# A change to a kernel

A Trainium2 kernel in raw Bass. Each change is traced through the code before it is run; then its result is given, and at the end why.

## The inputs

The reference program's inputs, by name, type and shape:

~~~text
x: float32 [2, 2048, 512]
ctx_1024: float32 [2, 77, 512]
L0_xattn_sa_wq: float32 [512, 512]
L0_xattn_sa_wk: float32 [512, 512]
L0_xattn_sa_wv: float32 [512, 512]
L0_xattn_sa_wo: float32 [512, 512]
L0_xattn_ca_wq: float32 [512, 512]
L0_xattn_ca_wk: float32 [512, 512]
L0_xattn_ca_wv: float32 [512, 512]
L0_xattn_ca_wo: float32 [512, 512]
L0_xattn_g_sa: float32 [512]
L0_xattn_b_sa: float32 [512]
L0_xattn_g_qca: float32 [512]
L0_xattn_b_qca: float32 [512]
L0_xattn_g_kca: float32 [512]
L0_xattn_b_kca: float32 [512]
L0_xattn_g_vca: float32 [512]
L0_xattn_b_vca: float32 [512]
L0_xattn_g_out: float32 [512]
L0_xattn_b_out: float32 [512]
L0_xattn_ffn_w1: float32 [2048, 512]
L0_xattn_ffn_b1: float32 [2048]
L0_xattn_ffn_w2: float32 [512, 2048]
L0_xattn_ffn_b2: float32 [512]
L1_xattn_W_qkv: float32 [1536, 512]
L1_xattn_b_qkv: float32 [1536]
L1_xattn_W_o: float32 [512, 512]
L1_xattn_b_o: float32 [512]
L1_xattn_ln_gamma: float32 [512]
L1_xattn_ln_beta: float32 [512]
~~~

## The kernel

This version passes the check below. Parts that the changes do not touch are left out, as marked.

~~~python
from contextlib import ExitStack
import concourse.bass as bass
from concourse import mybir
F32 = mybir.dt.float32
F32R = mybir.dt.float32r
ALU = mybir.AluOpType
ACT = mybir.ActivationFunctionType
AX = mybir.AxisListType
P = 128
BATCH, SEQ, D = 2, 2048, 512
CTX = 77
HEADS, DH = 16, 32
DFF = 4 * D
KC = D // P
GROUP = P // DH
CHUNK = 512
TILES = CHUNK // P
CHUNKS = SEQ // CHUNK
KT = SEQ // P
BANKS = 8
EPS = 1e-5
SCALE = float(DH) ** -0.5
STREAMS = range(BATCH)
class Tally:
    def __init__(self, sem, per, credit=False, ahead=0):
        self.sem, self.per, self.start = sem, per, per if credit else ahead
        self.given = per - ahead if credit else 0
    def at(self, it, k):
        return it * self.per + (k + self.start)
class Chain:
    def __init__(self, eng, tally, it):
        self.eng, self.tally, self.it, self.n = eng, tally, it, 0
    def link(self, ins):
        self.n += 1
        return ins.then_inc(self.tally.sem, 1)
    def settle(self, alone=None):
        value = self.tally.at(self.it, self.n)
        if alone:
            alone.wait(self.eng, self.tally.sem, value)
        else:
            self.eng.wait_ge(self.tally.sem, value)
    def end(self):
        assert self.n == self.tally.per, (self.n, self.tally.per)
class Alone:
    def __init__(self, sem):
        self.sem = sem
    def wait(self, eng, sem, value):
        eng.wait_ge(sem, value)
        eng.sem_inc(self.sem, 1)
class Ring:
# ... lines 51 to 55 left out
    def bank(self, e):
        return e % self.banks
    def free(self, it, e):
        back = e - self.banks
        r = self.readers[back]
        n = self.readers[:back % len(self.readers)].count(r) + 1 - (self.tallies[r].per if back < 0 else 0)
        return self.tallies[r].sem, self.tallies[r].at(it, n)
def split_product(pe, out, pairs):
    n = len(pairs)
    for i, ((ah, al), (bh, bl)) in enumerate(pairs):
        pe.matmul(out, ah, bh, start=(i == 0), stop=False)
        pe.matmul(out, ah, bl, start=False, stop=False)
        last = pe.matmul(out, al, bh, start=False, stop=(i == n - 1))
    return last
def transposes(pe, bank, src, kc, ident):
    for t in range(TILES):
        last = pe.transpose(bank[:, t * P:(t + 1) * P], src[:, t, kc * P:(kc + 1) * P], ident)
    return last
LN_STEPS = 3 * TILES
def make_constants(nc, ctx):
    ident = ctx.enter_context(nc.sbuf_tensor("ident", [P, P], F32))
    ones = ctx.enter_context(nc.sbuf_tensor("ones", [P, DH], F32))
    minus_half = ctx.enter_context(nc.sbuf_tensor("minus_half", [P, TILES], F32))
    made = ctx.enter_context(nc.semaphore("constants_made"))
    with nc.Block() as block:
        @block.gpsimd
        def _(pool):
            pool.memset(ones[:], 1.0).then_inc(made, 1)
            pool.memset(minus_half[:], -0.5).then_inc(made, 1)
            pool.memset(ident[:], 0.0).then_inc(made, 1)
            pool.wait_ge(made, 3)
            pool.affine_select(out=ident[:], in_=ident[:], compare_op=ALU.not_equal, fill=1.0, base=0,
                               pattern=[[-1, P]], channel_multiplier=1).then_inc(made, 1)
            pool.wait_ge(made, 4)
    sp_alone = Alone(ctx.enter_context(nc.semaphore("sync_waits")))
    dve_alone = Alone(ctx.enter_context(nc.semaphore("vector_waits")))
    return ident, ones, minus_half, sp_alone, dve_alone
def split_weights(nc, name, jobs, raw):
    with ExitStack() as ctx:
        loaded = [ctx.enter_context(nc.semaphore(f"{name}_w_loaded{i}")) for i in range(2)]
        hi_made = ctx.enter_context(nc.semaphore(f"{name}_w_hi"))
        lo_made = ctx.enter_context(nc.semaphore(f"{name}_w_lo"))
        block = ctx.enter_context(nc.Block())
        @block.sync
        def _(sp):
            for n, (src, hi, lo) in enumerate(jobs):
                if n >= 2:
                    sp.wait_ge(lo_made, n - 1)
                sp.dma_start(raw[n % 2][:], src).then_inc(loaded[n % 2], 16)
        @block.scalar
        def _(act):
            for n, (src, hi, lo) in enumerate(jobs):
                act.wait_ge(loaded[n % 2], 16 * (n // 2 + 1))
                act.activation(hi, raw[n % 2][:], ACT.Copy).then_inc(hi_made, 1)
        @block.vector
        def _(dve):
            for n, (src, hi, lo) in enumerate(jobs):
                dve.wait_ge(hi_made, n + 1)
                dve.tensor_tensor(lo, raw[n % 2][:], hi.bitcast(F32), ALU.subtract).then_inc(lo_made, 1)
            dve.wait_ge(lo_made, len(jobs))
def rows_of(a, t=TILES):
    return a.rearrange("(t p) n -> p t n", p=P)
def load_broadcast(eng, dst, src, sem):
    return eng.dma_start(dst, src.rearrange("(a n) -> a n", a=1).to_broadcast(list(dst.shape))).then_inc(sem, 16)
def project_qkv(nc, const, x, wq, wk, wv, gain_d, bias_d, scratch):
    ident, ones, minus_half, sp_alone, dve_alone = const
    xn_d, q_hi_d, q_lo_d, k_hi_d, k_lo_d, v_d = scratch
# ... lines 123 to 130 stand in the diff
        xn = [sb(f"xn{s}", [P, TILES, D]) for s in STREAMS]
        xT = [[sb(f"xT{p}{s}", [P, KC, CHUNK], F32R) for p in ("hi", "lo")] for s in STREAMS]
        stage = [{n: [sb(f"{n}T{p}{s}", [P, KC, CHUNK], F32R) for p in ("hi", "lo")] for n in "qk"} for s in STREAMS]
        vst = [sb(f"v{s}", [P, TILES, D]) for s in STREAMS]
# ... lines 135 to 272 stand in the diff
def self_attention(nc, const, scratch, oT_d):
    ident, ones, minus_half, sp_alone, dve_alone = const
    xn_d, q_hi_d, q_lo_d, k_hi_d, k_lo_d, v_d = scratch
    STACK = 3 * DH
    ROWS = STACK + 2
    STEPS = BATCH * CHUNKS
    GROUPS = HEADS // GROUP
    QBUF, PBUF = 4, 4
    UNITS = TILES * GROUP * CHUNKS
    ALL_UNITS = UNITS + 1
    UB, SB = 3, 3
    UNIT_BANKS, SCORE_BANKS, O_BANK, L_BANK = 0, UB, UB + SB, UB + SB + 1
    DIRECT = (2, 5, 8, 11, 14)
    ADDED = [kt for kt in range(KT) if kt not in DIRECT]
    ADDS = len(ADDED) - 1
    NO_UNITS, TURN_AT = 2, 12
    SLOTS = [4 * (kt != NO_UNITS) + (kt - 1 in DIRECT) for kt in range(KT)]
    EARLY = ALL_UNITS - sum(SLOTS[:TURN_AT + 1])
    assert sum(SLOTS) == ALL_UNITS
    SUMS_AT = sum(SLOTS[:NO_UNITS]) - 1
    with ExitStack() as ctx:
        def sb(name, shape, dt=F32):
            return ctx.enter_context(nc.sbuf_tensor("b_" + name, shape, dt))
        def tally(name, per, credit=False):
            return Tally(ctx.enter_context(nc.semaphore("b_" + name)), per, credit)
        kst = [sb(f"k_stack{b}", [ROWS, GROUP, SEQ], F32R) for b in STREAMS]
        qst = [sb(f"q_stack{i}", [ROWS, GROUP, CHUNK], F32R) for i in range(QBUF)]
        vt = [sb(f"v{b}", [P, KT, P]) for b in STREAMS]
        probs = [sb(f"probs{i}", [P, GROUP, CHUNK]) for i in range(PBUF)]
        part_max = [sb(f"part_max{i}", [P, TILES * GROUP, CHUNKS]) for i in range(2)]
        neg_max = [sb(f"neg_max{i}", [P, TILES * GROUP]) for i in range(2)]
        row_hi = [sb(f"row_hi{i}", [GROUP, CHUNK], F32R) for i in range(2)]
        row_lo = [sb(f"row_lo{i}", [GROUP, CHUNK], F32R) for i in range(2)]
        added = [sb(f"added{i}", [P, GROUP, CHUNK]) for i in range(2)]
        o_sb = [sb(f"o{i}", [P, CHUNK]) for i in range(2)]
        inv = [sb(f"inv{i}", [P, CHUNK]) for i in range(2)]
        psum = ctx.enter_context(nc.psum_tensor("b_psum", [P, BANKS, 512], F32))
        k_loaded = [tally(f"k_loaded{b}", 64) for b in STREAMS]
        q_loaded = [tally(f"q_loaded{i}", 48 * STEPS // QBUF) for i in range(QBUF)]
        rows_loaded = [tally(f"rows_loaded{i}", 32 * STEPS // QBUF) for i in range(QBUF)]
# ... lines 313 to 326 left out
        ones_made = ctx.enter_context(nc.semaphore("b_ones_made"))
# ... lines 328 to 333 left out
        def same_bank_before(n):
            per = STEPS * ALL_UNITS
# ... lines 336 to 338 left out
        def _(pool):
            for b in STREAMS:
                pool.memset(kst[b][STACK:ROWS].bitcast(F32), 1.0).then_inc(ones_made, 1)
            pool.sem_inc(adds.sem, adds.given)
            def body(it):
                for q in range(STEPS):
                    for i, kt in enumerate(ADDED):
                        if i == 0:
                            continue
                        n, total = q * KT + kt, added[q % 2][:]
                        pool.wait_ge(exped.sem, exped.at(it, GROUP * (n + 1)))
                        if i == 1:
                            pool.wait_ge(l_done.sem, l_done.at(it, q - 1))
                            before = probs[(q * KT + ADDED[0]) % PBUF][:]
                        else:
                            pool.wait_ge(adds.sem, adds.at(it, q * ADDS + i - 1))
                            before = total
                        pool.tensor_tensor(total, before, probs[n % PBUF][:], ALU.add).then_inc(adds.sem, 1)
# ... lines 357 to 360 left out
        def _(sp):
            sp.sem_inc(pv_done.sem, pv_done.per)
            sp.sem_inc(l_done.sem, l_done.per)
            for i in range(2):
                sp.sem_inc(o_stored[i].sem, o_stored[i].per)
# ... lines 366 to 376 left out
            def send_rows(it, q):
                sp_alone.wait(sp, rows_made.sem, rows_made.at(it, q + 1))
# ... lines 379 to 381 left out
            def store_o(it, q):
                sp_alone.wait(sp, o_made.sem, o_made.at(it, q + 1))
                sp.dma_start(oT_d[bass.ds(it * P, P), tokens(q):tokens(q) + CHUNK], o_sb[q % 2][:]).then_inc(
                    o_stored[q % 2].sem, 16)
            def body(it, last):
                for q in range(STEPS):
                    if q == 0:
                        sp_alone.wait(sp, pv_done.sem, pv_done.at(it, 0))
                        load_k(it, 1)
                    if q == CHUNKS and not last:
                        sp_alone.wait(sp, pv_done.sem, pv_done.at(it, CHUNKS * KT))
                        load_k(it + 1, 0)
                    if q + 2 < STEPS or not last:
                        sp_alone.wait(sp, pv_done.sem, pv_done.at(it, (q - 1) * KT))
                        load_q(*((it, q + 2) if q + 2 < STEPS else (it + 1, q + 2 - STEPS)))
                    if q >= 1:
                        store_o(it, q - 1)
                    if q + 1 < STEPS:
                        send_rows(it, q + 1)
                    elif not last:
                        send_rows(it + 1, 0)
                store_o(it, STEPS - 1)
# ... lines 404 to 413 left out
        def _(pe):
# ... lines 415 to 433 left out
            def body(it, last_group):
                pending = None
                for q in range(STEPS):
                    todo = iter(units_of(q, last_group))
                    def units(n):
                        for _ in range(n):
                            step, u = next(todo, (0, None))
# ... lines 441 to 493 left out
        def _(act):
# ... lines 495 to 500 left out
            def body(it):
                for q in range(STEPS):
                    for kt in range(KT):
                        n = q * KT + kt
                        act.wait_ge(pv_done.sem, pv_done.at(it, n - PBUF + 1))
                        if (kt - PBUF) % KT in ADDED:
                            step, which = (q if kt >= PBUF else q - 1), ADDED.index((kt - PBUF) % KT)
                            act.wait_ge(adds.sem, adds.at(it, step * ADDS + max(which, 1)))
                        for h in range(GROUP):
                            act.wait_ge(scored.sem, scored.at(it, GROUP * n + h + 1))
                            act.activation(probs[n % PBUF][:, h, :], psum[:, SCORE_BANKS + (GROUP * n + h) % SB, :],
                                           ACT.Exp, scale=SCALE).then_inc(exped.sem, 1)
                        if kt == 0 and q >= 1:
                            copy_o(it, q - 1)
                copy_o(it, STEPS - 1)
# ... lines 516 to 519 left out
        def _(dve):
# ... lines 521 to 548 left out
            def body(it, last):
                for q in range(STEPS):
                    todo = units_of(q, last)
                    for step, u in todo[:SUMS_AT]:
                        unit(it, step, u)
                    if q >= 1:
                        finish_o(it, q - 1)
                    for step, u in todo[SUMS_AT:]:
                        unit(it, step, u)
                finish_o(it, STEPS - 1)
# ... lines 559 to 563 left out
def context_keys(nc, const, name, ctx_d, wk_d, wv_d, norms, biases, kblk, values):
    ident, ones, minus_half, sp_alone, dve_alone = const
    with ExitStack() as ctx:
        def sb(n, shape, dt=F32):
            return ctx.enter_context(nc.sbuf_tensor(f"{name}_{n}", shape, dt))
        def sem(n):
            return ctx.enter_context(nc.semaphore(f"{name}_{n}"))
        rows = sb("ctx", [CTX, BATCH, D])
        w = [sb("wk", [P, KC, D]), sb("wv", [P, KC, D])]
        xT = [sb("kin_T", [P, KC, BATCH * CTX]), sb("vin_T", [P, KC, BATCH * CTX])]
# ... lines 574 to 577 left out
        stats, mv = sb("stats", [CTX, BATCH, 6]), sb("mv", [CTX, BATCH, 2])
        veps, rstd = sb("veps", [CTX, BATCH]), sb("rstd", [CTX, BATCH])
        psum = ctx.enter_context(nc.psum_tensor(f"{name}_psum", [P, BANKS, 512], F32))
        loaded, zeroed, veps_made, rstd_made = sem("loaded"), sem("zeroed"), sem("veps_made"), sem("rstd_made")
        steps, normed, filled, emptied = sem("vector_steps"), sem("normed"), sem("filled"), sem("emptied")
# ... lines 583 to 585 left out
        def _(sp):
            sp.dma_start(rows[:], ctx_d.rearrange("(b n) d -> n b d", b=BATCH)).then_inc(loaded, 16)
            for i, d in enumerate((wk_d, wv_d)):
                sp.dma_start(w[i][:], d.rearrange("(c p) n -> p c n", p=P)).then_inc(loaded, 16)
# ... lines 590 to 593 left out
            if biases:
                sp.dma_start(kbias[:], biases[0]).then_inc(loaded, 16)
                load_broadcast(sp, vbias[:], biases[1], loaded)
        @block.gpsimd
        def _(pool):
            pool.memset(kblk[:], 0.0).then_inc(zeroed, 1)
            if norms:
                pool.wait_ge(veps_made, 1)
                pool.tensor_tensor(rstd[:], veps[:], minus_half[0:CTX, 0:BATCH], ALU.pow).then_inc(rstd_made, 1)
        @block.vector
        def _(dve):
            chain = Chain(dve, Tally(steps, 0), 0)
            dve.wait_ge(loaded, 16 * LOADS)
            if norms:
# ... lines 608 to 613 left out
                dve.tensor_scalar(veps[:], mv[:, :, 1], EPS, None, ALU.add).then_inc(veps_made, 1)
# ... lines 615 to 619 left out
                dve.wait_ge(rstd_made, 1)
                for i in range(2):
                    for b in range(BATCH):
                        dve.scalar_tensor_tensor(y[i][:, b, :], y[i][:, b, :], rstd[:, b:b + 1], gb[i][1][:],
                                                 ALU.mult, ALU.add).then_inc(normed, 1)
            for i in range(2):
                for c in range(KC):
                    dve.wait_ge(filled, i * KC + c + 1)
                    dve.tensor_copy(xT[i][:, c, :], psum[:, i * KC + c, 0:BATCH * CTX]).then_inc(emptied, 1)
            dve.wait_ge(zeroed, 1)
            for c in range(KC):
                dve.wait_ge(filled, 2 * KC + c + 1)
                for h in range(GROUP):
                    r = slice(h * DH, (h + 1) * DH)
                    out = kblk[r, :, c, h * CTX:(h + 1) * CTX]
                    src = psum[r, c, 0:BATCH * CTX].rearrange("p (b n) -> p b n", b=BATCH)
                    if biases:
                        dve.tensor_scalar(out, src, kbias[r, c:c + 1], None, ALU.add).then_inc(emptied, 1)
                    else:
                        dve.tensor_copy(out, src).then_inc(emptied, 1)
            for b in range(BATCH):
                dve.wait_ge(filled, 3 * KC + b + 1)
                src = psum[0:CTX, KC + b, :]
                if biases:
                    dve.tensor_tensor(values[:, b, :], src, vbias[:], ALU.add).then_inc(emptied, 1)
                else:
                    dve.tensor_copy(values[:, b, :], src).then_inc(emptied, 1)
            dve.wait_ge(emptied, 2 * KC + KC * GROUP + BATCH)
        @block.tensor
        def _(pe):
            pe.wait_ge(loaded, 16 * LOADS)
            if norms:
                pe.wait_ge(normed, 2 * BATCH)
            for i in range(2):
                for c in range(KC):
# ... lines 655 to 657 left out
                    last.then_inc(filled, 1)
            pe.wait_ge(emptied, 2 * KC)
            for c in range(KC):
                for k in range(KC):
                    last = pe.matmul(psum[:, c, 0:BATCH * CTX], w[0][:, k, c * P:(c + 1) * P], xT[0][:, k, :],
                                     start=(k == 0), stop=(k == KC - 1))
                last.then_inc(filled, 1)
            for b in range(BATCH):
                for k in range(KC):
                    last = pe.matmul(psum[0:CTX, KC + b, :], xT[1][:, k, b * CTX:(b + 1) * CTX], w[1][:, k, :],
                                     start=(k == 0), stop=(k == KC - 1))
                last.then_inc(filled, 1)
def attention_order(first):
    tiles = BATCH * TILES
    places = {}
    def put(slot, place, steps):
        places.setdefault((slot, place), []).extend(steps)
    def steps(kind, ahead, s, which):
        return [(kind, ahead, s, j) for j in which]
    def projected(ahead, s, t):
        return [("out0", ahead, s, t)] + ([("n2", ahead, s, t - 1)] if t else []) + [("n1", ahead, s, t)]
    if first:
        put(4, 0, [("split", 1, 0, 0)])
        put(5, 0, projected(1, 0, 0))
        put(5, 1, projected(1, 0, 1))
        put(6, 0, projected(1, 0, 2))
        put(6, 1, projected(1, 0, 3) + [("split", 1, 1, 0), ("n2", 1, 0, 3)])
        put(7, 0, steps("turn", 1, 0, (0, 1)))
        put(7, 1, steps("turn", 1, 0, (2, 3)))
        put(8, 0, steps("q", 1, 0, (0, 1)))
        put(8, 1, steps("q", 1, 0, (2, 3)))
        put(9, 0, projected(1, 1, 0))
        put(9, 1, projected(1, 1, 1))
        put(10, 0, projected(1, 1, 2))
        put(10, 1, projected(1, 1, 3) + [("n2", 1, 1, 3)])
        put(0, 0, steps("turn", 0, 1, range(KC)))
        put(1, 0, steps("q", 0, 1, (0,)))
        put(2, 0, steps("q", 0, 1, (1,)))
        put(3, 0, steps("q", 0, 1, (2,)))
        put(3, 1, steps("q", 0, 1, (3,)))
    else:
        for ahead, s, turn, q in ((0, 1, 10, (0, 0, 1, 2)), (1, 0, 4, (5, 6, 8, 9))):
# ... lines 700 to 706 stand in the diff
            return [(kind, tile, g) for g in groups] if 0 <= tile < tiles else []
        if not first and i in (2, 2 + TILES):
            order.append(("residual", (i - 2) // TILES, 0))
        order += at("soft", i - 1) + at("scores", i) + ([] if first else at("n2", i - 4))
        order += at("pT", i - 2, (0, 1)) + at("out", i - 3) + at("pT", i - 2, (2,)) + places.get((i, 0), [])
        order += at("pT", i - 2, (3,)) + at("exp", i) + places.get((i, 1), []) + at("pv", i - 2)
    return order
def cross_attention(nc, const, name, first, x_d, out_d, oT_d, wo0_d, wq_d, wo_d, vectors, q_bias_d, kblk, values):
    ident, ones, minus_half, sp_alone, dve_alone = const
    GW = GROUP * CTX
    N = BATCH * TILES
    with ExitStack() as ctx:
        def sb(n, shape, dt=F32):
            return ctx.enter_context(nc.sbuf_tensor(f"{name}_{n}", shape, dt))
        def tally(n, per, credit=False):
            return Tally(ctx.enter_context(nc.semaphore(f"{name}_{n}")), per, credit)
        weights = ([("wo0", wo0_d)] if first else []) + [("wq", wq_d), ("wo", wo_d)]
        w = {n: (sb(n + "_hi", [P, KC, D], F32R), sb(n + "_lo", [P, KC, D], F32R)) for n, _ in weights}
        vec = [sb(f"vec{i}", [P, D]) for i in range(len(vectors))]
        q_bias = None if first else sb("q_bias", [P, KC])
        oT = sb("oT", [P, KC, CHUNK]) if first else None
        xin = sb("xin", [P, TILES, D]) if first else None
        x = [sb(f"x{s}", [P, TILES, D]) for s in STREAMS]
        xT = [[sb(f"xT{p}{s}", [P, KC, CHUNK], F32R) for p in ("hi", "lo")] for s in STREAMS]
        qT = [sb(f"qT{s}", [P, KC, CHUNK]) for s in STREAMS]
        probs = [sb(f"probs{i}", [P, HEADS, CTX]) for i in range(3)]
        pT = sb("pT", [CTX, HEADS, P])
        o2T = [[sb(f"o2T{p}{i}", [P, KC, P], F32R) for p in ("hi", "lo")] for i in range(2)]
        y = [sb(f"y{s}", [P, TILES, D]) for s in STREAMS]
        row_max = sb("row_max", [P, HEADS])
        row_sum, row_inv = ([sb(f"{n}{i}", [P, HEADS]) for i in range(2)] for n in ("row_sum", "row_inv"))
        stats, mv = sb("stats", [P, TILES, 6]), sb("mv", [P, TILES, 2])
        veps, rstd = sb("veps", [P, TILES]), sb("rstd", [P, TILES])
        psum = ctx.enter_context(nc.psum_tensor(f"{name}_psum", [P, BANKS, 512], F32))
        RING = 2
        PREP_BANKS, ATT_BANKS, S_BANK = 0, RING, 2 * RING
        split_weights(nc, name, [(d.rearrange("(c p) n -> p c n", p=P), w[n][0][:], w[n][1][:]) for n, d in weights], qT)
        order = attention_order(first)
        prep = [(kind, s, j) for s in STREAMS for kind in (("out0",) if first else ()) + ("turn", "q")
                for j in range(4)]
# ... lines 747 to 754 left out
        def was_read(it, e):
            events, readers, read = (prep, prep_readers, prep_read) if e in prep else (att, att_readers, att_read)
# ... lines 757 to 766 left out
        veps_made, rstd_made, normed = tally("veps_made", N), tally("rstd_made", N), tally("normed", N)
# ... lines 768 to 771 left out
        stored = [tally(f"stored{s}", 16, True) for s in STREAMS]
        params = ctx.enter_context(nc.semaphore(f"{name}_params"))
# ... lines 774 to 787 left out
        def run(eng, prepare, attend):
            for kind, _, s, j in start:
                prepare(0, kind, s, j)
            def body(it, last):
                for e in order:
                    if is_prep(e):
                        kind, ahead, s, j = e
                        if not (last and ahead):
                            prepare(it + 1 if ahead else it, kind, s, j)
                    else:
                        attend(it, *e)
# ... lines 799 to 802 left out
        def _(sp):
            for s in STREAMS:
                sp.sem_inc(stored[s].sem, stored[s].per)
            for v, d in zip(vec, vectors):
                load_broadcast(sp, v[:], d, params)
            if not first:
                sp.dma_start(q_bias[:], q_bias_d).then_inc(params, 16)
            def tokens(it, s):
                return bass.ds(it * CHUNK + s * SEQ, CHUNK)
            def load_oT(it, s, wait=True):
                if wait:
                    sp_alone.wait(sp, oT_lo.sem, oT_lo.at(it, s))
                sp.dma_start(oT[:], oT_d[:, tokens(it, s)].rearrange("(c p) n -> p c n", p=P)).then_inc(oT_loaded.sem, 16)
            def load_xin(it, s, wait=True):
                if wait:
                    sp_alone.wait(sp, *was_read(it - 1 + s, ("out0", 1 - s, TILES - 1)))
                sp.dma_start(xin[:], rows_of(x_d[tokens(it, s), :])).then_inc(xin_loaded.sem, 16)
            def load_x(it, s, wait=True):
                if wait:
                    sp_alone.wait(sp, *was_read(it - 1, ("turn", s, KC - 1)))
                sp.dma_start(x[s][:], rows_of(x_d[tokens(it, s), :])).then_inc(x_loaded[s].sem, 16)
            def load_y(it, s):
                sp_alone.wait(sp, stored[s].sem, stored[s].at(it, 0))
# ... lines 826 to 832 left out
            def body(it, last):
                if first and not last:
                    load_oT(it + 1, 0)
                    load_xin(it + 1, 0)
                    load_oT(it + 1, 1)
                if not first and not last:
                    load_x(it + 1, 0)
                    load_x(it + 1, 1)
                store(it, 0)
                if not last:
                    load_xin(it + 1, 1) if first else load_y(it + 1, 0)
                store(it, 1)
                if not first and not last:
                    load_y(it + 1, 1)
# ... lines 847 to 861 left out
        def _(pool):
            def inverse_root(it, n, t):
                pool.wait_ge(veps_made.sem, veps_made.at(it, n + 1))
                pool.tensor_tensor(rstd[:, t:t + 1], veps[:, t:t + 1], minus_half[:, 0:1], ALU.pow).then_inc(
                    rstd_made.sem, 1)
# ... lines 867 to 885 left out
        def _(pe):
# ... lines 887 to 912 left out
            def attend(it, kind, i, g):
# ... lines 914 to 939 left out
                else:
                    pe.wait_ge(*was_read(it, ("pv", i, 0)))
                    hi, lo = o2T[i % 2]
# ... lines 943 to 947 left out
        def _(act):
# ... lines 949 to 984 left out
        def _(dve):
# ... lines 986 to 1027 left out
            def attend(it, kind, i, g):
# ... lines 1029 to 1046 left out
                elif kind == "pv":
                    n = att.index((kind, i, g))
                    dve.wait_ge(pv_hi.sem, pv_hi.at(it, i + 1))
                    hi, lo = (a[:].rearrange("p c n -> p (c n)") for a in o2T[i % 2])
# ... lines 1051 to 1070 left out
def mlp(nc, const, x_d, out_d, w1_d, w2_d, b1_d, b2_d, gain_d, bias_d):
    ident, ones, minus_half, sp_alone, dve_alone = const
    PART = 2
    PARTS = DFF // P // PART
    RING, ACC = 4, 4
    SLOTS = range(2)
    N = BATCH * CHUNKS // 2
    with ExitStack() as ctx:
        def sb(n, shape, dt=F32):
            return ctx.enter_context(nc.sbuf_tensor(f"m_{n}", shape, dt))
        def tally(n, per, credit=False, ahead=0):
            return Tally(ctx.enter_context(nc.semaphore(f"m_{n}")), per, credit, ahead)
        w1 = [sb(f"w1_{p}", [P, KC, DFF], F32R) for p in ("hi", "lo")]
        w2 = [sb(f"w2_{p}", [P, DFF // P, D], F32R) for p in ("hi", "lo")]
        gain, bias, b2 = sb("gain", [P, D]), sb("bias", [P, D]), sb("b2", [P, D])
# ... lines 1086 to 1088 left out
        hT = [sb(f"hT_{p}", [P, KC, CHUNK], F32R) for p in ("hi", "lo")]
        relu = [sb(f"relu{i}", [P, CHUNK]) for i in range(2)]
        hidden = [[sb(f"hidden_{p}{i}", [P, PART, CHUNK], F32R) for p in ("hi", "lo")] for i in range(2)]
        stats, mv = sb("stats", [P, TILES, 6]), sb("mv", [P, TILES, 2])
        veps, rstd = sb("veps", [P, TILES]), sb("rstd", [P, TILES])
        psum = ctx.enter_context(nc.psum_tensor("m_psum", [P, BANKS, 512], F32))
        jobs = [(w1_d[k * P:(k + 1) * P, :], w1[0][:, k, :], w1[1][:, k, :]) for k in range(KC)]
        raw = [x[0][:].rearrange("p t n -> p (t n)"), x[1][:].rearrange("p t n -> p (t n)")]
        split_weights(nc, "m1", jobs, raw)
        jobs = [(w2_d[k * 4 * P:(k + 1) * 4 * P, :].rearrange("(c p) n -> p c n", p=P),
                 w2[0][:, 4 * k:4 * k + 4, :], w2[1][:, 4 * k:4 * k + 4, :]) for k in range(KC)]
        split_weights(nc, "m2", jobs, x)
        MADE = PARTS * PART
        EVENTS = MADE + KC
        d_emptied = tally("vector_emptied", 2 * KC, True, KC)
        a_emptied = tally("scalar_emptied", 2 * MADE, True)
        ring = Ring(RING, ("A" * MADE + "D" * KC) * 2, {"D": d_emptied, "A": a_emptied})
        filled = tally("filled", 2 * EVENTS, ahead=KC)
        hi_made = tally("hT_hi_made", 2 * KC, ahead=KC)
        hidden_made = tally("hidden_made", 2 * MADE, True)
        split = tally("hidden_hi_made", 2 * MADE)
        part_used = tally("part_used", 2 * PARTS, True)
        out_emptied = tally("out_emptied", 2 * TILES, True)
        loaded = [tally(f"loaded{s}", 16) for s in SLOTS]
        stored = [tally(f"stored{s}", 16, True) for s in SLOTS]
        steps = tally("vector_steps", 2 * LN_STEPS, ahead=LN_STEPS)
        veps_made, rstd_made = tally("veps_made", 2, ahead=1), tally("rstd_made", 2, ahead=1)
# ... lines 1116 to 1118 left out
        params = ctx.enter_context(nc.semaphore("m_params"))
        block = ctx.enter_context(nc.Block())
        def event(s, j):
            return s * EVENTS + j
# ... lines 1123 to 1133 left out
            def body(it, last):
                for s in SLOTS:
                    if s == 0:
                        load(it, 1)
                    elif not last:
                        load(it + 1, 0)
                    sp_alone.wait(sp, out_emptied.sem, out_emptied.at(it, (s + 1) * TILES))
                    sp.dma_start(rows_of(out_d[bass.ds(it * (2 * CHUNK) + s * CHUNK, CHUNK), :]), x[s][:]).then_inc(
                        stored[s].sem, 16)
# ... lines 1143 to 1151 left out
            def norm(it, s, k):
                pool.wait_ge(veps_made.sem, veps_made.at(it, k))
                pool.tensor_tensor(rstd[:], veps[:], minus_half[:], ALU.pow).then_inc(rstd_made.sem, 1)
                pool.wait_ge(x_read.sem, x_read.at(it, k))
                pool.tensor_tensor(x[s][:], x[s][:], b2[:].unsqueeze(1).to_broadcast([P, TILES, D]),
                                   ALU.add).then_inc(b2_added.sem, 1)
# ... lines 1158 to 1192 left out
            def body(it, last):
                for s in SLOTS:
                    pe.wait_ge(d_emptied.sem, d_emptied.at(it, s * KC))
                    up(it, s, 0)
                    for part in range(1, PARTS):
                        up(it, s, part)
                        down(it, s, part - 1)
                    if s == 0 or not last:
                        turn(it, s, event(s, MADE))
                    down(it, s, PARTS - 1)
# ... lines 1203 to 1214 left out
            def body(it, last):
                for s in SLOTS:
                    for j in range(MADE):
                        e, n = event(s, j), s * MADE + j
                        act.wait_ge(filled.sem, filled.at(it, e + 1))
                        act.wait_ge(hidden_made.sem, hidden_made.at(it, n - 1))
                        act.activation(relu[j % 2][:], psum[:, ring.bank(e), :], ACT.Relu,
                                       bias=b1[:, j:j + 1]).then_inc(a_emptied.sem, 1)
                    if s == 0 or not last:
                        turn(it, s, event(s, MADE))
# ... lines 1225 to 1233 left out
            def norm(it, s, k, chain):
                x_ = x[s]
                dve.wait_ge(loaded[s].sem, loaded[s].at(it + 1 if k == 2 else it, 16))
                for t in range(TILES):
                    chain.link(dve.bn_stats(stats[:, t, :], x_[:, t, :]))
                chain.settle(dve_alone)
                for t in range(TILES):
                    chain.link(dve.bn_aggr(mv[:, t, :], stats[:, t, :]))
                chain.settle()
                dve.tensor_scalar(veps[:], mv[:, :, 1], EPS, None, ALU.add).then_inc(veps_made.sem, 1)
                for t in range(TILES):
                    last = chain.link(dve.scalar_tensor_tensor(h[:, t, :], x_[:, t, :], mv[:, t, 0:1], gain[:],
                                                               ALU.subtract, ALU.mult))
                chain.settle()
                dve.sem_inc(x_read.sem, 1)
                dve.wait_ge(rstd_made.sem, rstd_made.at(it, k))
                for t in range(TILES):
                    last = dve.scalar_tensor_tensor(h[:, t, :], h[:, t, :], rstd[:, t:t + 1], bias[:],
                                                    ALU.mult, ALU.add)
                last.then_inc(h_made.sem, 1)
# ... lines 1254 to 1289 left out
        xn, v = dram("xn_scratch", [tokens, D]), dram("v_scratch", [tokens, D])
# ... lines 1291 to 1345 left out
~~~

## The check

Each version is built for the chip and then run in the instruction-level simulator with its race detector on. The run must end, and the outputs must be finite and agree with the reference within bounds. A version can fail by a data race, a semaphore race, a deadlock, NaN or inf, wrong values, a read of memory that it has not written, or a refusal by the build. The simulator fills memory that was never written with NaN and refuses most reads of bytes that still belong to an earlier tile. The race detector takes semaphore waits and drains, with what follows from them, as order. Queue order serves between TensorE's matmuls and transposes, except in the row-tile case below; on another engine it does not order a compute instruction's write after an earlier compute instruction's read, whatever the distance. It also counts as data races, when nothing orders them, two engines on one PSUM bank and 32-partition quadrant, reads included; two matmuls from different row tiles of one tiling mode into one bank and quadrant; and two Pool instructions in which different Q7 cores both read or both write the same 16 partitions, the cores being counted from each operand's start partition. A wait on an engine's compute instruction covers its earlier compute instructions. Most reads of SBUF or PSUM bytes last written under another tensor's name are refused, padding included.

## Change 1, to the kernel above

~~~diff
--- before.py
+++ after.py
@@ -123,8 +123,8 @@
     with ExitStack() as ctx:
         def sb(name, shape, dt=F32):
             return ctx.enter_context(nc.sbuf_tensor("a_" + name, shape, dt))
-        def tally(name, per, credit=False):
-            return Tally(ctx.enter_context(nc.semaphore("a_" + name)), per, credit)
+        def tally(name, per, credit=False, ahead=0):
+            return Tally(ctx.enter_context(nc.semaphore("a_" + name)), per, credit, ahead)
         w = {n: (sb(f"w{n}_hi", [P, KC, D], F32R), sb(f"w{n}_lo", [P, KC, D], F32R)) for n in "qkv"}
         gain, bias = sb("gain", [P, D]), sb("bias", [P, D])
         xin = [sb(f"xin{s}", [P, TILES, D]) for s in STREAMS]
@@ -135,138 +135,192 @@
         stats, mv = sb("stats", [P, TILES, 6]), sb("mv", [P, TILES, 2])
         veps, rstd = sb("veps", [P, TILES]), sb("rstd", [P, TILES])
         psum = ctx.enter_context(nc.psum_tensor("a_psum", [P, BANKS, 512], F32))
-        raw = [xin[0][:].rearrange("p t n -> p (t n)"), xin[1][:].rearrange("p t n -> p (t n)")]
-        jobs = []
-        for n, src in (("q", wq), ("k", wk), ("v", wv)):
-            jobs.append((src.rearrange("(c p) n -> p c n", p=P),
-                         w[n][0][:], w[n][1][:]))
-        split_weights(nc, "a", jobs, xin)
+        raws = (stage[1]["q"][0], stage[1]["k"][0], stage[1]["k"][1])
+        jobs = [(src.rearrange("(c p) n -> p c n", p=P), raw[:].bitcast(F32), w[n][0][:], w[n][1][:])
+                for n, src, raw in zip("qkv", (wq, wk, wv), raws)]
         PER_STREAM = 4 * 4
         params = ctx.enter_context(nc.semaphore("a_params"))
+        w_hi, w_lo = (ctx.enter_context(nc.semaphore("a_w_" + n)) for n in ("hi", "lo"))
+        w_loaded = [ctx.enter_context(nc.semaphore("a_w_loaded" + n)) for n in "qkv"]
         loaded = [tally(f"x_loaded{s}", 16) for s in STREAMS]
         normed = [tally(f"normed{s}", 1, True) for s in STREAMS]
-        filled = tally("bank_filled", 2 * PER_STREAM)
-        hi_made = tally("hi_made", 2 * 12)
-        emptied = tally("bank_emptied", 2 * PER_STREAM, True)
-        steps = tally("vector_steps", 2 * LN_STEPS)
-        veps_made = tally("veps_made", 2)
-        rstd_made = tally("rstd_made", 2)
+        filled = tally("bank_filled", 2 * PER_STREAM, ahead=KC)
+        hi_made = tally("hi_made", 2 * 12, ahead=KC)
+        emptied = tally("bank_emptied", 2 * PER_STREAM, True, ahead=KC)
+        steps = tally("vector_steps", 2 * LN_STEPS, ahead=LN_STEPS)
+        veps_made = tally("veps_made", 2, ahead=1)
+        rstd_made = tally("rstd_made", 2, ahead=1)
         stored = [{n: tally(f"{n}_stored{s}", 16 * (2 if n in "qk" else 1), True) for n in ("xn", "q", "k", "v")}
                   for s in STREAMS]
         ring = Ring(BANKS, "D" * (2 * PER_STREAM), {"D": emptied})
         block = ctx.enter_context(nc.Block())
-        def event(s, j):
-            return s * PER_STREAM + j
+        def events(s, last):
+            kinds = ("q", "k", "v") if last and s == 1 else ("q", "k", "turn", "v")
+            return [(kind, 1 - s if kind == "turn" else s, c, s * PER_STREAM + 4 * n + c, s * 12 + 4 * n + c)
+                    for n, kind in enumerate(kinds) for c in range(4)]
+        first_turn = [("turn", 0, c, c - KC, c - KC) for c in range(KC)]
+        def iterations(eng, body):
+            with eng.Fori(0, CHUNKS - 1) as it:
+                body(it, False)
+            body(CHUNKS - 1, True)
         @block.scalar
         def _(act):
+            def load_x(it, s):
+                act.wait_ge(normed[s].sem, normed[s].at(it, 0))
+                act.dma_start(xin[s][:], rows_of(x[bass.ds(it * CHUNK + s * SEQ, CHUNK), :])).then_inc(loaded[s].sem, 16)
+            def split(n):
+                src, raw, hi, lo = jobs[n]
+                act.wait_ge(w_loaded[n], 16)
+                act.activation(hi, raw, ACT.Copy).then_inc(w_hi, 1)
+            def step(it, kind, s, c, e, n):
+                if kind == "v":
+                    return
+                hi = xT[s][0] if kind == "turn" else stage[s][kind][0]
+                if kind in "qk" and c == 0:
+                    act.wait_ge(stored[s][kind].sem, stored[s][kind].at(it, 0))
+                act.wait_ge(filled.sem, filled.at(it, e + 1))
+                act.activation(hi[:, c, :], psum[:, ring.bank(e), :], ACT.Copy).then_inc(hi_made.sem, 1)
+            def body(it, last):
+                for s in STREAMS:
+                    if not last:
+                        load_x(it + 1, s)
+                    for event in events(s, last):
+                        step(it, *event)
+            for s in STREAMS:
+                act.sem_inc(normed[s].sem, normed[s].per)
+                load_x(0, s)
             load_broadcast(act, gain[:], gain_d, params)
             load_broadcast(act, bias[:], bias_d, params)
-            for s in STREAMS:
-                act.sem_inc(normed[s].sem, normed[s].per)
-            with act.Fori(0, CHUNKS) as it:
-                for s in STREAMS:
-                    act.wait_ge(normed[s].sem, normed[s].at(it, 0))
-                    act.dma_start(xin[s][:], rows_of(x[bass.ds(it * CHUNK + s * SEQ, CHUNK), :])).then_inc(loaded[s].sem, 16)
-                for s in STREAMS:
-                    for j in range(12):
-                        e = event(s, j)
-                        part, c = divmod(j, 4)
-                        hi = (xT[s][0], stage[s]["q"][0], stage[s]["k"][0])[part]
-                        if part and c == 0:
-                            st = stored[s]["qk"[part - 1]]
-                            act.wait_ge(st.sem, st.at(it, 0))
-                        act.wait_ge(filled.sem, filled.at(it, e + 1))
-                        act.activation(hi[:, c, :], psum[:, ring.bank(e), :], ACT.Copy).then_inc(hi_made.sem, 1)
+            split(0)
+            split(1)
+            for event in first_turn:
+                step(0, *event)
+            split(2)
+            act.wait_ge(w_lo, len(jobs))
+            iterations(act, body)
         @block.gpsimd
         def _(pool):
-            with pool.Fori(0, CHUNKS) as it:
-                for s in STREAMS:
-                    pool.wait_ge(veps_made.sem, veps_made.at(it, s + 1))
-                    pool.tensor_tensor(rstd[:], veps[:], minus_half[:], ALU.pow).then_inc(rstd_made.sem, 1)
+            def inverse_root(it, n):
+                pool.wait_ge(veps_made.sem, veps_made.at(it, n))
+                pool.tensor_tensor(rstd[:], veps[:], minus_half[:], ALU.pow).then_inc(rstd_made.sem, 1)
+            def body(it, last):
+                inverse_root(it, 1)
+                if not last:
+                    inverse_root(it, 2)
+            inverse_root(0, 0)
+            iterations(pool, body)
         @block.vector
         def _(dve):
-            dve.sem_inc(emptied.sem, emptied.per)
-            dve.wait_ge(params, 32)
-            with dve.Fori(0, CHUNKS) as it:
+            def norm(chain, it, s, n):
+                dve.wait_ge(loaded[s].sem, loaded[s].at(it, 16))
+                dve.wait_ge(stored[s]["xn"].sem, stored[s]["xn"].at(it, 0))
+                x_, y_ = xin[s], xn[s]
+                for t in range(TILES):
+                    chain.link(dve.bn_stats(stats[:, t, :], x_[:, t, :]))
+                chain.settle(dve_alone)
+                for t in range(TILES):
+                    chain.link(dve.bn_aggr(mv[:, t, :], stats[:, t, :]))
+                chain.settle()
+                dve.tensor_scalar(veps[:], mv[:, :, 1], EPS, None, ALU.add).then_inc(veps_made.sem, 1)
+                for t in range(TILES):
+                    chain.link(dve.scalar_tensor_tensor(y_[:, t, :], x_[:, t, :], mv[:, t, 0:1], gain[:],
+                                                        ALU.subtract, ALU.mult))
+                chain.settle()
+                dve.wait_ge(rstd_made.sem, rstd_made.at(chain.it, n))
+                for t in range(TILES):
+                    last = dve.scalar_tensor_tensor(y_[:, t, :], y_[:, t, :], rstd[:, t:t + 1], bias[:],
+                                                    ALU.mult, ALU.add)
+                last.then_inc(normed[s].sem, 1)
+            def split(n):
+                src, raw, hi, lo = jobs[n]
+                dve.wait_ge(w_hi, n + 1)
+                dve.tensor_tensor(lo, raw, hi.bitcast(F32), ALU.subtract).then_inc(w_lo, 1)
+            def step(it, kind, s, c, e, n):
+                bank = psum[:, ring.bank(e), :]
+                if kind == "v":
+                    if c == 0:
+                        dve.wait_ge(stored[s]["v"].sem, stored[s]["v"].at(it, 0))
+                    dve.wait_ge(filled.sem, filled.at(it, e + 1))
+                    dve.tensor_copy(vst[s][:, c, :], bank).then_inc(emptied.sem, 1)
+                    return
+                hi, lo = xT[s] if kind == "turn" else stage[s][kind]
+                if kind in "qk" and c == 0:
+                    dve.wait_ge(stored[s][kind].sem, stored[s][kind].at(it, 0))
+                dve.wait_ge(hi_made.sem, hi_made.at(it, n + 1))
+                dve.tensor_tensor(lo[:, c, :], bank, hi[:, c, :].bitcast(F32), ALU.subtract).then_inc(emptied.sem, 1)
+            def body(it, last):
                 chain = Chain(dve, steps, it)
                 for s in STREAMS:
-                    dve.wait_ge(loaded[s].sem, loaded[s].at(it, 16))
-                    dve.wait_ge(stored[s]["xn"].sem, stored[s]["xn"].at(it, 0))
-                    x_, y_ = xin[s], xn[s]
-                    for t in range(TILES):
-                        chain.link(dve.bn_stats(stats[:, t, :], x_[:, t, :]))
-                    chain.settle(dve_alone)
-                    for t in range(TILES):
-                        chain.link(dve.bn_aggr(mv[:, t, :], stats[:, t, :]))
-                    chain.settle()
-                    dve.tensor_scalar(veps[:], mv[:, :, 1], EPS, None, ALU.add).then_inc(veps_made.sem, 1)
-                    for t in range(TILES):
-                        chain.link(dve.scalar_tensor_tensor(y_[:, t, :], x_[:, t, :], mv[:, t, 0:1], gain[:],
-                                                            ALU.subtract, ALU.mult))
-                    chain.settle()
-                    dve.wait_ge(rstd_made.sem, rstd_made.at(it, s + 1))
-                    for t in range(TILES):
-                        last = dve.scalar_tensor_tensor(y_[:, t, :], y_[:, t, :], rstd[:, t:t + 1], bias[:],
-                                                        ALU.mult, ALU.add)
-                    last.then_inc(normed[s].sem, 1)
-                    for j in range(PER_STREAM):
-                        e = event(s, j)
-                        part, c = divmod(j, 4)
-                        if part < 3:
-                            hi, lo = (xT[s], stage[s]["q"], stage[s]["k"])[part]
-                            if part and c == 0:
-                                st = stored[s]["qk"[part - 1]]
-                                dve.wait_ge(st.sem, st.at(it, 0))
-                            dve.wait_ge(hi_made.sem, hi_made.at(it, s * 12 + j + 1))
-                            dve.tensor_tensor(lo[:, c, :], psum[:, ring.bank(e), :], hi[:, c, :].bitcast(F32),
-                                              ALU.subtract).then_inc(emptied.sem, 1)
-                        else:
-                            if c == 0:
-                                dve.wait_ge(stored[s]["v"].sem, stored[s]["v"].at(it, 0))
-                            dve.wait_ge(filled.sem, filled.at(it, e + 1))
-                            dve.tensor_copy(vst[s][:, c, :], psum[:, ring.bank(e), :]).then_inc(emptied.sem, 1)
+                    for event in events(s, last):
+                        if event[0] == "k" and event[2] == 0 and not (last and s == 1):
+                            norm(chain, it + s, 1 - s, s + 1)
+                        step(it, *event)
+            dve.sem_inc(emptied.sem, emptied.given)
+            dve.wait_ge(params, 32)
+            chain = Chain(dve, steps, 0)
+            chain.n = -LN_STEPS
+            norm(chain, 0, 0, 0)
+            split(0)
+            split(1)
+            for event in first_turn:
+                step(0, *event)
+            split(2)
+            iterations(dve, body)
         @block.tensor
         def _(pe):
-            with pe.Fori(0, CHUNKS) as it:
+            def step(it, kind, s, c, e, n):
+                bank = psum[:, ring.bank(e), :]
+                if e >= 0:
+                    pe.wait_ge(*ring.free(it, e))
+                if kind == "turn":
+                    if c == 0:
+                        ahead = 1 if s == 0 and e >= 0 else 0
+                        pe.wait_ge(normed[s].sem, normed[s].at(it + ahead, 1))
+                    last = transposes(pe, bank, xn[s], c, ident[:])
+                elif kind == "v":
+                    wh, wl = w["v"]
+                    last = split_product(pe, bank, [
+                        ((xT[s][0][:, k, c * P:(c + 1) * P], xT[s][1][:, k, c * P:(c + 1) * P]),
+                         (wh[:, k, :], wl[:, k, :])) for k in range(KC)])
+                else:
+                    if kind == "q" and c == 0:
+                        turned = PER_STREAM - 4 if s == 1 else -4
+                        pe.wait_ge(emptied.sem, emptied.at(it, turned))
+                    wh, wl = w[kind]
+                    last = split_product(pe, bank, [
+                        ((wh[:, k, c * P:(c + 1) * P], wl[:, k, c * P:(c + 1) * P]),
+                         (xT[s][0][:, k, :], xT[s][1][:, k, :])) for k in range(KC)])
+                last.then_inc(filled.sem, 1)
+            def body(it, last):
                 for s in STREAMS:
-                    pe.wait_ge(normed[s].sem, normed[s].at(it, 1))
-                    for j in range(PER_STREAM):
-                        e = event(s, j)
-                        part, c = divmod(j, 4)
-                        bank = psum[:, ring.bank(e), :]
-                        pe.wait_ge(*ring.free(it, e))
-                        if part == 0:
-                            last = transposes(pe, bank, xn[s], c, ident[:])
-                        elif part < 3:
-                            if part == 1 and c == 0:
-                                pe.wait_ge(emptied.sem, emptied.at(it, event(s, 4)))
-                            wh, wl = w["qk"[part - 1]]
-                            last = split_product(pe, bank, [
-                                ((wh[:, k, c * P:(c + 1) * P], wl[:, k, c * P:(c + 1) * P]),
-                                 (xT[s][0][:, k, :], xT[s][1][:, k, :])) for k in range(KC)])
-                        else:
-                            wh, wl = w["v"]
-                            last = split_product(pe, bank, [
-                                ((xT[s][0][:, k, c * P:(c + 1) * P], xT[s][1][:, k, c * P:(c + 1) * P]),
-                                 (wh[:, k, :], wl[:, k, :])) for k in range(KC)])
-                        last.then_inc(filled.sem, 1)
+                    for event in events(s, last):
+                        step(it, *event)
+            for event in first_turn:
+                step(0, *event)
+            pe.wait_ge(w_lo, len(jobs))
+            pe.wait_ge(emptied.sem, emptied.per)
+            iterations(pe, body)
         @block.sync
         def _(sp):
+            for n, (src, raw, hi, lo) in enumerate(jobs):
+                sp.dma_start(raw, src).then_inc(w_loaded[n], 16)
             for s in STREAMS:
                 for n in ("xn", "q", "k", "v"):
                     sp.sem_inc(stored[s][n].sem, stored[s][n].per)
-            with sp.Fori(0, CHUNKS) as it:
+            def body(it, last):
                 for s in STREAMS:
                     tokens = bass.ds(it * CHUNK + s * SEQ, CHUNK)
+                    end = {kind: e + 1 for kind, _, c, e, _ in events(s, last) if c == 3}
                     sp_alone.wait(sp, normed[s].sem, normed[s].at(it, 1))
                     sp.dma_start(rows_of(xn_d[tokens, :]), xn[s][:]).then_inc(stored[s]["xn"].sem, 16)
-                    for part, (n, hi_d, lo_d) in enumerate((("q", q_hi_d, q_lo_d), ("k", k_hi_d, k_lo_d))):
-                        sp_alone.wait(sp, emptied.sem, emptied.at(it, event(s, 4 * part + 8)))
+                    for n, hi_d, lo_d in (("q", q_hi_d, q_lo_d), ("k", k_hi_d, k_lo_d)):
+                        sp_alone.wait(sp, emptied.sem, emptied.at(it, end[n]))
                         for d, buf in zip((hi_d, lo_d), stage[s][n]):
                             sp.dma_start(d[:, tokens].rearrange("(c p) n -> p c n", p=P),
                                          buf[:].bitcast(F32)).then_inc(stored[s][n].sem, 16)
-                    sp_alone.wait(sp, emptied.sem, emptied.at(it, event(s, 16)))
+                    sp_alone.wait(sp, emptied.sem, emptied.at(it, end["v"]))
                     sp.dma_start(rows_of(v_d[tokens, :]), vst[s][:]).then_inc(stored[s]["v"].sem, 16)
+            iterations(sp, body)
             for s in STREAMS:
                 for n in ("xn", "q", "k", "v"):
                     sp_alone.wait(sp, stored[s][n].sem, stored[s][n].at(CHUNKS, 0))
@@ -700,7 +754,7 @@
             put(turn, 0, steps("turn", 1, s, (0, 1)))
             put(turn, 1, steps("turn", 1, s, (2, 3)))
             for c in range(KC):
-                put(q[c], 0, steps("q", ahead, s, (c,)))
+                put(q[c], 1, steps("q", ahead, s, (c,)))
     order = []
     for i in range(tiles + 4):
         def at(kind, tile, groups=(0,)):
~~~

### Trace

1. Hunks in order.
   - `tally` in `project_qkv` gains `ahead`.
   - The weight split leaves `split_weights`. `raws` becomes `stage[1]["q"][0]`, `stage[1]["k"][0]`, `stage[1]["k"][1]`, with new semaphores `w_hi`, `w_lo` and three `w_loaded`.
   - `filled`, `hi_made`, `emptied`, `steps`, `veps_made`, `rstd_made` get `ahead`.
   - `events`, `first_turn` and `iterations` reorder the work: the transposes of the other stream run between k and v, and the last chunk is peeled.
   - Scalar, Pool, vector, tensor and sync programs are rewritten on those.
   - In `attention_order` (not first) the q steps go from place 0 to place 1.

2. Tally arithmetic. `emptied` has per 32, credit, ahead 4: `start` is 32 and `given` is 28, so `dve.sem_inc(emptied.sem, emptied.given)` gives 28. The first turn adds 4, making 32. `at(0, e+1)` for e = -4 is 29 and for e = -1 is 32, which is right. `filled.at(0, e+1)` for e = -4 is -3+4 = 1. `hi_made.at(0, n+1)` for n = -4 is 1. A full iteration has 32 events and 24 hi copies, matching the pers. The last has 28 events, and nothing after it counts from it except the final `stored` waits.

3. Ring. `first_turn` uses banks -4%8 = 4 to 7, and `if e >= 0` skips the free wait; these banks have had no earlier use under this tensor. Event 0 uses bank 0: back = -8, n = 24+1-32 = -7, value 25, met by the 28 given. Event 4 uses bank 4: back = -4, value 29, which is the emptying of event -4. In iteration 1, event 0 waits 57, the emptying of event 24 of iteration 0, also bank 0. The last s = 1 has q 16–19, k 20–23, v 24–27 without gaps. The ring holds.

4. Do q matmuls see a finished xT? For s = 1, `turned` is 12: turn events 8–11 end at `at(it, 12)`. For s = 0 it is -4: turn events 24–27 of the previous iteration end at 28, and 28-32 = -4. At it = 0 that asks only 28, which is too early for the first turn. However `pe.wait_ge(emptied.sem, emptied.per)` before `iterations` asks 32, and that line settles it.

5. xT overwritten too early? The turn at (it, s=0) writes `xT[1]`, last read by the v products of (it-1, s=1). The scalar engine writes after `filled` of that turn, a later TensorE instruction than those products; VectorE follows through `hi_made`. Its own earlier read of xT hi is ordered too, since TensorE had waited `emptied` before q. The other stream mirrors this.

6. norm. Head: `chain.n = -12`, steps start 12, so the first settle is at(0, -8) = 4, then 8, then 12. In iteration 0: 16, 20, 24, then 28, 32, 36; iteration 1 begins at 24+12 = 36. `rstd_made.at(it, n)` is 2it+n+1: 1 at the head, then 2, 3, then 4. Pool's `inverse_root` uses the same n, with one per last iteration; VectorE skips norm by `not (last and s == 1)`. Counts match. A new veps write follows the rstd wait, and Pool's new rstd write follows `veps_made`, which covers the earlier VectorE reads. stats and mv are reused after the settles.

7. xn reuse. `norm(chain, it + s, 1 - s, s + 1)` at s = 0 waits `stored[1]["xn"].at(it, 0)`, that is 16it+16, so chunk it-1 has been stored. At s = 1 it waits (it+1)*16+16 for stream 0, so chunk it's store, which sync issues first in its iteration. TensorE's transposes from the old xn were covered by the `hi_made` waits VectorE passed in the earlier turn. The turn waits `normed[0].at(it+1, 1)` = it+3, meaning it+2 norms plus the credit, which is the right one; `normed[1].at(it, 1)` = it+2 likewise.

8. xin. `load_x(it + 1, s)` waits normed at it+2, which is chunk it's norm finished. For stream 1 that norm lies between q and k of s = 0 on VectorE, before the scalar engine reaches s = 1. No two loads of one semaphore are in flight together. Each norm waits 16(it+1).

9. Can the engines block in a circle? Head: the scalar engine does split 0, split 1, turn, split 2; VectorE does norm, split 0, split 1, turn, split 2. The scalar splits need only the DMAs; norm needs xin, params and Pool; TensorE needs normed. Afterwards `w_lo` reaches 3 for both waiters. Steady state: TensorE q and k fill eight banks, the turn needs q banks emptied and the norm, and VectorE empties q and then norms. Sync's waits lag VectorE's. The scalar engine waits only on earlier stores. No cycle.

10. Raw bytes in `stage[1]`. Each is [P, 4, 512] F32R bitcast to F32; the source rearranges to [128, 4, 512], no cast in the DMA. Each raw is written under the stage name before it is read. Who overwrites them? The scalar engine writes `stage[1]["q"][0]` and `["k"][0]` only after `act.wait_ge(w_lo, len(jobs))`, so VectorE's reads are over; its own split reads precede `w_hi`, hence `w_lo`. `["k"][1]` is written by VectorE itself, whose queue does not order that against its split 2 read. Before the write it waits `hi_made` of an instruction the scalar engine issued after the `w_lo` wait. That orders both engines' reads. Stage is no TensorE operand; w hi and lo are still written as F32R by engines.

11. TensorE reads w after `w_lo` 3, which implies `w_hi` 3. SBUF does not grow, since raws alias existing buffers; five semaphores are small against the 256 on the core, of which some are reserved.

12. Stores. `end` yields q s*16+4, k s*16+8, v s*16+16, or 28 in the last s = 1. `emptied.at` of those means hi and lo are both written. The refill waits `stored[...].at(it, 0)` on both engines for q and k, on VectorE for v.

13. `attention_order`. q slots are 0, 0, 1, 2 and 5, 6, 8, 9; turns are at 4 and 10. No slot has both, so the order among prep events is unchanged, as is the order among attention events. Stream 1's last q is at slot 2, before its scores at slot 4; stream 0's q begins at slot 5, after scores of tile 3 at slot 3. The moved steps now follow `pT` group 3 and `exp`, and precede `pv`; all the compute engines walk the one order. Prep and att have separate banks and reader lists. The `prepare` bodies are left out, so their waits are not seen; the printed rings are indexed by event rather than place.

14. Weighing. No fault was found. The riskiest new access is VectorE's write of `stage[1]["k"][1]` over the raw v weights, held by `act.wait_ge(w_lo, len(jobs))` with the later `hi_made` wait. The next is the first q product, held by the `emptied.per` wait. A pass is the forecast, with some doubt left for the unseen cross-attention lines.

Verdict before the run: it passes the check (chance of passing: 88 in 100).

### Result

The version passed the check.

## Why change 1 passed

A near version failed with a semaphore race:

~~~text
SemaphoreRace: Activation (I-84) waits for semaphore $104 a_w_loaded >= 16, which can be met by SP (I-1428) (incremented it to 16) and also by SP (I-1430) (incremented it to 48): on hardware the wait may pass after either.
~~~

From that version to this one:

~~~diff
--- before.py
+++ after.py
@@ -141,5 +141,6 @@
         PER_STREAM = 4 * 4
         params = ctx.enter_context(nc.semaphore("a_params"))
-        w_loaded, w_hi, w_lo = (ctx.enter_context(nc.semaphore("a_w_" + n)) for n in ("loaded", "hi", "lo"))
+        w_hi, w_lo = (ctx.enter_context(nc.semaphore("a_w_" + n)) for n in ("hi", "lo"))
+        w_loaded = [ctx.enter_context(nc.semaphore("a_w_loaded" + n)) for n in "qkv"]
         loaded = [tally(f"x_loaded{s}", 16) for s in STREAMS]
         normed = [tally(f"normed{s}", 1, True) for s in STREAMS]
@@ -170,5 +171,5 @@
             def split(n):
                 src, raw, hi, lo = jobs[n]
-                act.wait_ge(w_loaded, 16 * (n + 1))
+                act.wait_ge(w_loaded[n], 16)
                 act.activation(hi, raw, ACT.Copy).then_inc(w_hi, 1)
             def step(it, kind, s, c, e, n):
@@ -303,5 +304,5 @@
         def _(sp):
             for n, (src, raw, hi, lo) in enumerate(jobs):
-                sp.dma_start(raw, src).then_inc(w_loaded, 16)
+                sp.dma_start(raw, src).then_inc(w_loaded[n], 16)
             for s in STREAMS:
                 for n in ("xn", "q", "k", "v"):
~~~

The weight loads are where the near version broke. Sync issues three DMAs back to back, with no wait between them: `sp.dma_start(raw, src).then_inc(w_loaded[n], 16)`. Each has its own semaphore, so `act.wait_ge(w_loaded[n], 16)` can be met only by job n's load.

The near version put all three on one semaphore and waited for `16 * (n + 1)`. Its message says the first wait, for 16, can be met by I-1428, and also by I-1430, which brought the count to 48. These are likely the first and third weight loads. The three hunks between the versions change just the declaration, the wait and the increment.

The rule comes from the message and from the Trainium skill's DMA page: a DMA's increment of 16 is posted in parts by engines that finish independently, DMAs through one engine need not complete in order, and two in flight on one semaphore can fill each other's count. It asks for one semaphore per in-flight slot.

In the earlier kernel, `split_weights` used two `loaded` semaphores, and `sp.wait_ge(lo_made, n - 1)` held the third load until the first job had been split, so no semaphore had two loads in flight.

The raw bytes' reuse is kept by `act.wait_ge(w_lo, len(jobs))`.

On a chip. No chip run of this version is shown, and a pass in the simulator leaves that open.

The trace in hindsight. The forecast was right. Step 10 closed the reuse of the raw buffers, including `["k"][1]`, through `w_lo` and a later `hi_made`. The load semaphores got little: step 1 lists "three `w_loaded`" and step 9 says "The scalar splits need only the DMAs"; no step asks whether one load could meet another's wait, though step 8 asked that of `loaded`.

Step 7's waits are right: `normed[0].at(it+1, 1)` is it+3, which is it+2 norms plus the credit of 1, and `normed[1].at(it, 1)` is it+2, which is it+1 norms plus the credit, enough for chunk it of stream 1. Step 9 is false at "The scalar engine waits only on earlier stores": it also waits on `normed` in `load_x` and on `filled` in `step`; the version still ran to its end in the simulator.

Step 13 rested partly on left-out `prepare` bodies and wait lists; the pass settles that doubt in the simulator, as it does the counts of steps 2 to 12.

To carry over. When a change issues several DMA loads with no wait between them, check that each load's wait is on a semaphore that no other load in flight increments, unless the wait counts that load too.
